# A change to a kernel

A Trainium2 kernel in Tile for eight cores. Each change is traced through the code before it is run; then its result is given, and at the end why.

## The inputs

From the reference program:

~~~python
kernel_name = 'mk_audio_tower_d1_tok_audfeat256_r4_dcadad'
~~~

The reference program's inputs, by name, type and shape, before any split over the cores:

~~~text
x: bfloat16 [32, 256, 128]
L0_tok_filt: bfloat16 [8, 128]
L0_tok_W_k: bfloat16 [1024, 64]
L0_tok_b_k: bfloat16 [64]
L0_attn_Wq: bfloat16 [64, 64]
L0_attn_bq: bfloat16 [64]
L0_attn_Wk: bfloat16 [64, 64]
L0_attn_bk: bfloat16 [64]
L0_attn_Wv: bfloat16 [64, 64]
L0_attn_bv: bfloat16 [64]
L0_attn_Wo: bfloat16 [64, 64]
L0_attn_bo: bfloat16 [64]
L0_ffn_Wg: bfloat16 [64, 8]
L0_ffn_bg: bfloat16 [8]
L0_ffn_bias: bfloat16 [8]
L0_ffn_W1: bfloat16 [8, 64, 128]
L0_ffn_b1: bfloat16 [8, 128]
L0_ffn_W2: bfloat16 [8, 128, 64]
L0_ffn_b2: bfloat16 [8, 64]
~~~

## The kernel

This version passes the check below.

~~~python
import concourse.bass as bass
import concourse.tile as tile
from concourse import mybir
from concourse.libnrt import (
    PhysicalAddress,
    get_dma_mask_from_physical,
    logical_to_physical_core_id,
)
F32 = mybir.dt.float32
BF16 = mybir.dt.bfloat16
ACT = mybir.ActivationFunctionType
ALU = mybir.AluOpType
AX = mybir.AxisListType
ENG = mybir.EngineType
R = 124
CORES = ("core_a", "core_b", "hbm")
def input_shard_spec():
    return {"x": (CORES, None, None)}
def kernel(tc: tile.TileContext, ins: dict, outs: list) -> None:
    nc = tc.nc
    out = outs[0]
    v, s, g, t = nc.vector, nc.scalar, nc.gpsimd, nc.tensor
    W = {k[3:]: a for k, a in ins.items() if k.startswith("L0_")}
    with (
        tc.sbuf_pool(name="cst", bufs=1) as cst,
        tc.sbuf_pool(name="wk", bufs=2) as wk,
        tc.psum_pool(name="pt", bufs=1) as pt,
        tc.psum_pool(name="ps", bufs=3) as ps,
        tc.psum_pool(name="pz", bufs=2) as pz,
        tc.psum_pool(name="py", bufs=2) as py,
    ):
        H = [dict(), dict()]
        xin = cst.tile([128, 2, 2, 256], BF16, name="xin")
        filt = cst.tile([8, 128], BF16, name="filt")
        wtok = cst.tile([128, 8, 64], BF16, name="wtok")
        bkb = cst.tile([128, 64], BF16, name="bkb")
        wqb = cst.tile([64, 65], BF16, name="wqb")
        wkb = cst.tile([64, 65], BF16, name="wkb")
        wvb = cst.tile([64, 65], BF16, name="wvb")
        wo = cst.tile([64, 64], BF16, name="wo")
        bob = cst.tile([128, 64], BF16, name="bob")
        ident = cst.tile([128, 128], BF16, name="ident")
        oinv = cst.tile([128, 128], BF16, name="oinv")
        ones = cst.tile([128, 128], BF16, name="ones")
        zero = cst.tile([128, 512], BF16, name="zero")
        eps = cst.tile([128, 1], F32, name="eps")
        xT = [cst.tile([128, 2, 2, 132], BF16, name=f"xT{h}") for h in range(2)]
        hna = [cst.tile([128, 4, 128], BF16, name=f"hna{i}") for i in range(4)]
        cpad = [cst.tile([128, 128], BF16, name=f"cpad{i}") for i in range(2)]
        aw = cst.tile([128, 128], BF16, name="aw")
        vow = cst.tile([128, 67], BF16, name="vow")
        w1 = cst.tile([128, 8, 128], BF16, name="w1")
        w2 = cst.tile([128, 8, 64], BF16, name="w2")
        wg = cst.tile([128, 8], BF16, name="wg")
        b2 = cst.tile([128, 4, 64], BF16, name="b2")
        tie = cst.tile([1, 8], BF16, name="tie")
        fT = cst.tile([128, 8], BF16, name="fT")
        wp = cst.tile([128, 8, 64], BF16, name="wp")
        warm = pz.tile([128, 512], F32, name="warm", tag="z")
        def keep_warm(n):
            for _ in range(n):
                t.matmul(warm[:], ones[:], zero[:], start=True, stop=True)
        def xpose(h):
            xp = (pz if h else pt).tile([128, 2, 2, 128], BF16, name="xp", tag="z" if h else "t")
            for b in range(2):
                for c in range(2):
                    t.transpose(xp[:, b, c, :], xin[:, h, b, c * 128 : c * 128 + 128], ident[:])
            H[h]["xp"] = xp
        def xevac(h):
            v.tensor_copy(xT[h][:, :, :, 0:128], H[h]["xp"][:])
        def scale_filter(a, b):
            v.tensor_tensor(
                wp[:, a:b], wtok[:, a:b], fT[:, a:b].unsqueeze(2).broadcast_to([128, b - a, 64]), op=ALU.mult
            )
        def conv(h):
            hp = ps.tile([128, 4, 64], F32, name="hp", tag="s")
            t.matmul(hp[:], oinv[:], bkb[:].unsqueeze(1).broadcast_to([128, 4, 64]), start=True, stop=False)
            for f in range(8):
                for b in range(2):
                    for c in range(2):
                        m = (c + f) // 2
                        t.matmul(
                            hp[:, 2 * b + c, :], xT[h][:, b, (c + f) % 2, m : m + 128], wp[:, f, :],
                            start=False, stop=(f, b, c) == (7, 1, 1),
                        )
            h1 = wk.tile([128, 4, 64], F32, name="h1")
            s.activation(h1[:], hp[:], ACT.Relu)
            H[h]["h1"] = h1
        def fold_o():
            woT_ps = ps.tile([64, 64], BF16, name="woT_ps", tag="s")
            t.transpose(woT_ps[:], wo[:], ident[0:64, 0:64])
            woT = cst.tile([64, 64], BF16, name="woT")
            s.copy(woT[:], woT_ps[:])
            return woT
        def fold_attn(woT):
            wps = ps.tile([65, 130], F32, name="wps", tag="s")
            t.matmul(wps[:, 0:64], wqb[:], wkb[:, 0:64], start=True, stop=True)
            t.matmul(wps[:, 64:128], wvb[:], woT[:], start=True, stop=True)
            t.matmul(wps[:, 128:129], wqb[:], ident[0:64, 0:1], start=True, stop=True)
            t.matmul(wps[:, 129:130], wkb[:], ident[0:64, 0:1], start=True, stop=True)
            s.copy(aw[0:65, 0:64], wps[:, 0:64])
            s.copy(vow[0:65, 0:64], wps[:, 64:128])
            s.copy(vow[0:65, 64:65], ident[0:65, 64:65])
            s.copy(vow[0:65, 65:67], wps[:, 128:130])
        def ln_stats(h, key):
            src = H[h][key]
            st = wk.tile([128, 4, 6], F32, name="st")
            mv = wk.tile([128, 4, 2], F32, name="mv")
            for k in range(4):
                v.bn_stats(st[:, k, :], src[:, k, :])
            for k in range(4):
                v.bn_aggr(mv[:, k, :], st[:, k, :])
            xc = wk.tile([128, 4, 64], F32, name="xc")
            g.tensor_tensor(xc[:], src[:], mv[:, :, 0:1].broadcast_to([128, 4, 64]), op=ALU.subtract)
            H[h]["mv"], H[h]["xc"] = mv, xc
        def ln_rstd(h):
            lv = wk.tile([128, 4], F32, name="lv")
            rstd = wk.tile([128, 4, 1], F32, name="rstd")
            s.activation(lv[:], H[h]["mv"][:, :, 1], ACT.Ln, bias=eps[:])
            s.activation(rstd[:, :, 0], lv[:], ACT.Exp, scale=-0.5)
            H[h]["rstd"] = rstd
        def ln_scale(h, idx):
            v.tensor_tensor(
                hna[idx][:, :, 0:64], H[h]["xc"][:], H[h]["rstd"][:].broadcast_to([128, 4, 64]), op=ALU.mult
            )
        def ln_T(h, idx):
            z = idx == 1
            tp = (pz if z else pt).tile([128, 4, 128], BF16, name="tp", tag="z" if z else "t")
            for k in range(4):
                t.transpose(tp[:, k, :], hna[idx][:, k, :], ident[:])
            H[h]["tp"] = tp
        def ln_evac(h):
            hT = wk.tile([128, 4, 128], BF16, name="hT", bufs=4)
            v.tensor_copy(hT[:], H[h]["tp"][:])
            H[h]["hT"] = hT
        def attn_g(h):
            gp = ps.tile([128, 4, 128], F32, name="gp", tag="s")
            t.matmul(gp[:], aw[:], H[h]["hT"][:], start=True, stop=True)
            gs = wk.tile([128, 4, 128], BF16, name="gs")
            s.copy(gs[:], gp[:])
            H[h]["gs"] = gs
        def attn_v(h, eng):
            vp = ps.tile([128, 4, 67], F32, name="vp", tag="s")
            for k in range(4):
                t.matmul(vp[:, k, :], H[h]["hT"][:, k, :], vow[:], start=True, stop=True)
            vo = wk.tile([128, 4, 67], BF16, name="vo")
            if eng == "v":
                v.tensor_copy(vo[:], vp[:])
            else:
                s.copy(vo[:], vp[:])
            H[h]["vo"] = vo
        def attn_res(h):
            hb = wk.tile([128, 4, 64], F32, name="hb")
            g.tensor_tensor(hb[:], H[h]["h1"][:], bob[:].unsqueeze(1).broadcast_to([128, 4, 64]), op=ALU.add)
            H[h]["hb"] = hb
        def attn_mask(h):
            ne = wk.tile([128, 4, 2], F32, name="ne")
            g.tensor_scalar(ne[:], H[h]["vo"][:, :, 65:67], 0.0, -1.0, op0=ALU.is_equal, op1=ALU.mult)
            g.tensor_scalar(ne[:], ne[:], 1.0, None, op0=ALU.add)
            mk = wk.tile([128, 4], F32, name="mk")
            g.tensor_tensor(mk[:], ne[:, :, 0], ne[:, :, 1], op=ALU.mult)
            H[h]["mk"] = mk
        def attn_s(h, b):
            hT, gs = H[h]["hT"], H[h]["gs"]
            sp = ps.tile([128, 2, 2, 128], F32, name="sp", tag="s")
            for c in range(2):
                t.matmul(sp[:, c], gs[:, 2 * b + c, :], hT[:, 2 * b : 2 * b + 2, :], start=True, stop=True)
            H[h]["sp", b] = sp
        def attn_max(h, b):
            nm = wk.tile([128, 2, 1], F32, name="nm")
            v.tensor_reduce(nm[:], H[h]["sp", b][:, :, :, 0:R], axis=AX.XY, op=ALU.max, negate=True)
            dg = wk.tile([128, 2, 128], BF16, name="dg", bufs=4)
            g.affine_select(
                out=dg[:], in_=nm[:].broadcast_to([128, 2, 128]), compare_op=ALU.is_equal,
                fill=0.0, base=0, pattern=[[0, 2], [-1, 128]], channel_multiplier=1,
            )
            H[h]["dg", b] = dg
        def attn_st(h, b):
            d = H[h]
            hT, gs = d["hT"], d["gs"]
            st = ps.tile([128, 2, 256], F32, name="stp", tag="s")
            t.matmul(st[:], ones[:], zero[:], start=True, stop=False)
            for c in range(2):
                t.matmul(st[:, c], hT[:, 2 * b + c, :], gs[:, 2 * b : 2 * b + 2, :], start=False, stop=False)
            d["st", b] = st
        def attn_exp(h, b):
            d = H[h]
            st = d["st", b]
            t.matmul(
                st[:], ones[:],
                d["dg", b][:].rearrange("p c m -> p (c m)").unsqueeze(1).broadcast_to([128, 2, 256]),
                start=False, stop=True,
            )
            pb = wk.tile([128, 2, 256], BF16, name="pb")
            s.activation(pb[:], st[:], ACT.Exp, scale=0.125)
            d["pb", b] = pb
        def attn_pv(h, b):
            d = H[h]
            if b == 0:
                d["po"] = py.tile([128, 4, 65], F32, name="po", tag="y")
            vo, po, pb = d["vo"], d["po"], d["pb", b]
            for c in range(2):
                for cc in range(2):
                    t.matmul(
                        po[:, 2 * b + c, :], pb[0:R, cc, c * 128 : c * 128 + 128],
                        vo[0:R, 2 * b + cc, 0:65], start=cc == 0, stop=cc == 1,
                    )
        def attn_norm(h):
            d = H[h]
            po = d["po"]
            rs = wk.tile([128, 4, 1], F32, name="rs")
            v.reciprocal(rs[:], po[:, :, 64:65])
            rm = wk.tile([128, 4, 1], F32, name="rm")
            v.tensor_tensor(rm[:, :, 0], rs[:, :, 0], d["mk"][:], op=ALU.mult)
            at = wk.tile([128, 4, 64], F32, name="at")
            v.tensor_tensor(at[:], po[:, :, 0:64], rm[:].broadcast_to([128, 4, 64]), op=ALU.mult)
            d["at"] = at
        def attn_add(h):
            h2 = wk.tile([128, 4, 64], F32, name="h2")
            v.tensor_tensor(h2[:], H[h]["at"][:], H[h]["hb"][:], op=ALU.add)
            H[h]["h2"] = h2
        def gate_logits(h):
            gp = ps.tile([128, 4, 8], F32, name="gate", tag="s")
            for k in range(4):
                t.matmul(gp[:, k, :], H[h]["hT"][:, k, :], wg[:], start=True, stop=True)
            gl = wk.tile([128, 4, 8], F32, name="gl")
            s.copy(gl[:], gp[:])
            H[h]["gl"] = gl
        def gate_max(h):
            gl = H[h]["gl"]
            m8 = wk.tile([128, 4, 8], F32, name="m8")
            for k in range(4):
                v.max(m8[:, k, :], gl[:, k, :])
            dl = wk.tile([128, 4, 9], F32, name="dl")
            g.tensor_tensor(dl[:, :, 8], m8[:, :, 1], m8[:, :, 0], op=ALU.subtract)
            g.tensor_tensor(dl[:, :, 0:8], gl[:], m8[:, :, 0:1].broadcast_to([128, 4, 8]), op=ALU.subtract)
            sl = wk.tile([128, 4, 8], F32, name="sl")
            g.tensor_tensor(sl[:], gl[:], m8[:, :, 1:2].broadcast_to([128, 4, 8]), op=ALU.subtract)
            g.tensor_scalar(sl[:], sl[:], 0.0, None, op0=ALU.is_ge)
            H[h]["dl"], H[h]["sl"] = dl, sl
        def gate_exp(h):
            ex = wk.tile([128, 4, 9], F32, name="ex")
            s.activation(ex[:], H[h]["dl"][:], ACT.Exp)
            rr = wk.tile([128, 4, 1], F32, name="rr")
            wu = wk.tile([128, 4, 8], F32, name="wu")
            g.tensor_scalar(rr[:], ex[:, :, 8:9], 1.0, None, op0=ALU.add)
            g.tensor_tensor(wu[:], ex[:, :, 0:8], H[h]["sl"][:], op=ALU.mult)
            H[h]["rr"], H[h]["wu"] = rr, wu
        def gate_w(h):
            rr = H[h]["rr"]
            v.reciprocal(rr[:], rr[:])
            cw = cpad[h][:, 0:32].rearrange("p (k e) -> p k e", k=4)
            g.tensor_tensor(cw, H[h]["wu"][:], rr[:].broadcast_to([128, 4, 8]), op=ALU.mult)
            H[h]["cw"] = cw
        def diag_c(h, k):
            dc = wk.tile([128, 8, 128], BF16, name="dc", bufs=4)
            g.affine_select(
                out=dc[:], in_=H[h]["cw"][:, k, :].unsqueeze(2).broadcast_to([128, 8, 128]),
                compare_op=ALU.is_equal, fill=0.0, base=0, pattern=[[0, 8], [-1, 128]], channel_multiplier=1,
            )
            H[h]["dc", k] = dc
        def gate_T(h):
            ct_ps = pt.tile([128, 128], BF16, name="ct_ps", tag="t")
            t.transpose(ct_ps[:], cpad[h][:], ident[:])
            ct = wk.tile([128, 128], BF16, name="ct")
            v.tensor_copy(ct[:], ct_ps[:])
            H[h]["ct"] = ct
            H[h]["ob"] = cst.tile([128, 4, 64], BF16, name=f"ob{h}")
        def hidden(h, e, eng):
            zp = pz.tile([128, 4, 128], F32, name="zp", tag="z")
            t.matmul(zp[:], w1[:, e, :], H[h]["hT"][:], start=True, stop=True)
            hd = wk.tile([128, 4, 128], BF16, name="hd", bufs=16)
            if eng == "v":
                v.tensor_scalar(hd[:], zp[:], 0.0, None, op0=ALU.max)
            else:
                s.activation(hd[:], zp[:], ACT.Relu)
            H[h]["hd", e] = hd
        def expert_out(h, k):
            d = H[h]
            yp = py.tile([128, 8, 64], F32, name="yp", tag="y")
            for e in range(8):
                t.matmul(yp[:, e, :], d["hd", e][:, k, :], w2[:, e, :], start=True, stop=True)
            cy = wk.tile([128, 8, 64], BF16, name="cy", bufs=4)
            if ("dc", k) in d:
                s.copy(cy[:], yp[:])
            else:
                v.tensor_tensor(
                    cy[:], yp[:], d["cw"][:, k, :].unsqueeze(2).broadcast_to([128, 8, 64]), op=ALU.mult
                )
            d["cy", k] = cy
        def combine(h, k):
            d = H[h]
            if k % 2 == 0:
                d["fp"] = ps.tile([128, 2, 64], F32, name="fp", tag="s")
                t.matmul(d["fp"][:], d["ct"][:], b2[:, k : k + 2, :], start=True, stop=False)
            fp = d["fp"]
            for e in range(8):
                lhs = d["dc", k][:, e, :] if ("dc", k) in d else ident[:]
                t.matmul(fp[:, k % 2, :], lhs, d["cy", k][:, e, :], start=False, stop=k % 2 == 1 and e == 7)
            if k % 2:
                v.tensor_tensor(d["ob"][:, k - 1 : k + 1], fp[:], d["h2"][:, k - 1 : k + 1], op=ALU.add)
        with tc.manual_schedule(engines={ENG.PE, ENG.DVE, ENG.Activation, ENG.Pool, ENG.SP}):
            xv = ins["x"][:, :, :].rearrange("(h b) (p c) d -> h p b (c d)", h=2, c=2)
            wkv = W["tok_W_k"][:, :].rearrange("(f d) k -> d f k", f=8)
            nc.sync.dma_start(out=filt[:], in_=W["tok_filt"][:, :])
            nc.scalar.dma_start(out=wtok[:, 0:4], in_=wkv[:, 0:4])
            nc.sync.dma_start(out=xin[:, 0], in_=xv[0])
            nc.scalar.dma_start(out=wtok[:, 4:8], in_=wkv[:, 4:8])
            nc.sync.dma_start(out=xin[:, 1], in_=xv[1])
            s.preload_act_table_set("natural_log_exp_and_others")
            v.memset(ones[:], 1.0)
            v.memset(zero[:], 0.0)
            g.affine_select(
                out=ident[:], in_=ones[:], compare_op=ALU.is_equal, fill=0.0, base=0,
                pattern=[[-1, 128]], channel_multiplier=1,
            )
            nc.gpsimd.dma_start(out=bkb[:], in_=W["tok_b_k"][:].unsqueeze(0).broadcast_to([128, 64]))
            for wt, b in ((wqb, "bq"), (wkb, "bk"), (wvb, "bv")):
                nc.gpsimd.dma_start(out=wt[:, 64:65], in_=W["attn_" + b][:].unsqueeze(1))
            nc.gpsimd.dma_start(out=bob[:], in_=W["attn_bo"][:].unsqueeze(0).broadcast_to([128, 64]))
            for wt, w in ((wqb, "Wq"), (wkb, "Wk"), (wo, "Wo"), (wvb, "Wv")):
                nc.sync.dma_start(out=wt[:, 0:64], in_=W["attn_" + w][:, :])
            keep_warm(3)
            v.memset(oinv[:], 1.0 / 128.0)
            v.memset(eps[:], 1e-5)
            for a in xT:
                v.memset(a[:, :, :, 128:132], 0.0)
            for a in hna[0:1]:
                v.memset(a[:, :, 64:67], 1.0)
                v.memset(a[:, :, 67:128], 0.0)
            v.memset(wg[:], 0.0)
            for e in range(8):
                v.memset(tie[:, e : e + 1], -e * 2.0**-20)
            fT_ps = ps.tile([128, 8], BF16, name="fT_ps", tag="s")
            t.transpose(fT_ps[:], filt[:], ident[0:8, 0:8])
            v.tensor_copy(fT[:], fT_ps[:])
            keep_warm(2)
            xpose(0)
            scale_filter(0, 4)
            xevac(0)
            xpose(1)
            scale_filter(4, 8)
            xevac(1)
            conv(0)
            woT = fold_o()
            conv(1)
            v.memset(aw[:], 0.0)
            v.memset(vow[:], 0.0)
            for a in hna[1:]:
                v.memset(a[:, :, 64:67], 1.0)
                v.memset(a[:, :, 67:128], 0.0)
            v.memset(w1[64:128], 0.0)
            v.memset(b2[:], 0.0)
            for a in cpad:
                v.memset(a[:, 32:128], 0.0)
            nc.sync.dma_start(out=wg[0:64], in_=W["ffn_Wg"][:, :])
            nc.gpsimd.dma_start(out=wg[64:65], in_=W["ffn_bg"][:].unsqueeze(0))
            nc.gpsimd.dma_start(out=wg[65:66], in_=W["ffn_bias"][:].unsqueeze(0))
            nc.gpsimd.dma_start(out=wg[66:67], in_=tie[:])
            nc.sync.dma_start(out=w1[0:64], in_=W["ffn_W1"][:, :, :].rearrange("e d h -> d e h"))
            nc.sync.dma_start(out=w1[64:65], in_=W["ffn_b1"][:, :].unsqueeze(0))
            nc.sync.dma_start(out=w2[:], in_=W["ffn_W2"][:, :, :].rearrange("e h d -> h e d"))
            for k in range(4):
                nc.sync.dma_start(out=b2[8 * k : 8 * k + 8, k, :], in_=W["ffn_b2"][:, :])
            ln_stats(0, "h1")
            fold_attn(woT)
            ln_rstd(0)
            ln_stats(1, "h1")
            ln_rstd(1)
            keep_warm(2)
            ln_scale(0, 0)
            ln_T(0, 0)
            ln_scale(1, 1)
            ln_T(1, 1)
            ln_evac(0)
            ln_evac(1)
            attn_res(0)
            attn_res(1)
            attn_g(0)
            attn_v(0, "v")
            attn_g(1)
            attn_s(0, 0)
            attn_max(0, 0)
            attn_s(0, 1)
            attn_max(0, 1)
            attn_v(1, "s")
            attn_mask(0)
            attn_st(0, 0)
            attn_exp(0, 0)
            attn_st(0, 1)
            attn_exp(0, 1)
            attn_s(1, 0)
            attn_max(1, 0)
            attn_pv(0, 0)
            attn_s(1, 1)
            attn_max(1, 1)
            attn_pv(0, 1)
            attn_mask(1)
            attn_norm(0)
            attn_add(0)
            attn_st(1, 0)
            attn_exp(1, 0)
            attn_st(1, 1)
            attn_exp(1, 1)
            ln_stats(0, "h2")
            ln_rstd(0)
            attn_pv(1, 0)
            attn_pv(1, 1)
            attn_norm(1)
            ln_scale(0, 2)
            ln_T(0, 2)
            attn_add(1)
            ln_evac(0)
            gate_logits(0)
            hidden(0, 0, "s")
            ln_stats(1, "h2")
            hidden(0, 1, "s")
            gate_max(0)
            hidden(0, 2, "s")
            ln_rstd(1)
            gate_exp(0)
            hidden(0, 3, "v")
            ln_scale(1, 3)
            hidden(0, 4, "s")
            gate_w(0)
            ln_T(1, 3)
            hidden(0, 5, "s")
            ln_evac(1)
            hidden(0, 6, "v")
            hidden(0, 7, "s")
            gate_T(0)
            gate_logits(1)
            expert_out(0, 0)
            hidden(1, 0, "s")
            gate_max(1)
            gate_exp(1)
            expert_out(0, 1)
            hidden(1, 1, "s")
            combine(0, 0)
            gate_w(1)
            diag_c(1, 1)
            expert_out(0, 2)
            hidden(1, 2, "s")
            hidden(1, 3, "s")
            combine(0, 1)
            diag_c(1, 3)
            expert_out(0, 3)
            hidden(1, 4, "s")
            hidden(1, 5, "s")
            combine(0, 2)
            gate_T(1)
            hidden(1, 6, "s")
            combine(0, 3)
            hidden(1, 7, "s")
            expert_out(1, 0)
            expert_out(1, 1)
            combine(1, 0)
            expert_out(1, 2)
            combine(1, 1)
            expert_out(1, 3)
            combine(1, 2)
            combine(1, 3)
        ov = out[:, :, :].rearrange("(r h b) (p c) d -> h p r b (c d)", h=2, b=2, c=2)
        of = out[:, :, :].rearrange("(r b) l d -> r (b l d)", b=4)
        B1 = 248 * 64
        pieces = [(0, 0, 2), (1, 0, 1), (1, 1, 2)]
        land = [nc.dram_tensor(f"land{i}", [7, (b1 - b0) * B1], BF16).ap() for i, (_, b0, b1) in enumerate(pieces)]
        src_ap = [H[h]["ob"][0:R, 2 * b0 : 2 * b1].rearrange("p (b c) d -> p b (c d)", c=2) for h, b0, b1 in pieces]
        with tc.collective(replica_groups=[list(range(8))], shared_outs=land, sems=3) as cc:
            for arm in tc.SwitchCoreId([ENG.Pool, ENG.SP]):
                r = arm.logical % 8
                if r:
                    dst = logical_to_physical_core_id(arm.logical - r, arm.node_id_4, trn_type="TRN2")
                    pd = PhysicalAddress.from_phys(dst, node_id=arm.node_id_4)
                    mask = get_dma_mask_from_physical(arm.pa.phys, dst)
                    for i, (h, b0, b1) in enumerate(pieces):
                        cc.remote_dma(
                            land[i][r - 1].rearrange("(b p e) -> p b e", b=b1 - b0, p=R), src_ap[i],
                            remote_sem=cc.sems[i], pid=pd.pnc, routing_id=pd.rid, dma_engine_mask=mask,
                        )
                else:
                    cc.wait_entry_barrier(synchronizes=land)
                    tot = 0
                    for q in range(1, 8):
                        src = logical_to_physical_core_id(arm.logical + q, arm.node_id_4, trn_type="TRN2")
                        tot += bin(get_dma_mask_from_physical(src, arm.pa.phys)).count("1")
                    for i, (h, b0, b1) in enumerate(pieces):
                        nc.sync.dma_start(out=ov[h][:, 0, b0:b1], in_=src_ap[i])
                        cc.wait_inc(cc.sems[i], tot, acquire=[land[i]])
                        o0, o1 = (2 * h + b0) * B1, (2 * h + b1) * B1
                        nc.sync.dma_start(
                            out=of[1:8, o0:o1].rearrange("r (p e) -> r p e", p=16 * (b1 - b0)),
                            in_=land[i].rearrange("r (p e) -> r p e", p=16 * (b1 - b0)),
                        )
~~~

## The check

Each version is built for the chip and then run in the instruction-level simulator with its race detector on. The run must end, and the outputs must be finite and agree with the reference within bounds. A version can fail by a data race, a semaphore race, a deadlock, NaN or inf, wrong values, a read of memory that it has not written, or a refusal by the build. The simulator fills memory that was never written with NaN and refuses most reads of bytes that still belong to an earlier tile. Tile gives a tile its slot at its first write; tiles of one tag take their slots in the order in which the code first writes them, while other ready work may be reordered; a deadlock over slots is found when the kernel is built. The race detector takes semaphore waits and drains, with what follows from them, as order. Queue order serves between TensorE's matmuls and transposes, except in the row-tile case below; on another engine it does not order a compute instruction's write after an earlier compute instruction's read, whatever the distance. It also counts as data races, when nothing orders them, two engines on one PSUM bank and 32-partition quadrant, reads included; two matmuls from different row tiles of one tiling mode into one bank and quadrant; and two Pool instructions in which different Q7 cores both read or both write the same 16 partitions, the cores being counted from each operand's start partition. A wait on an engine's compute instruction covers its earlier compute instructions. Most reads of SBUF or PSUM bytes last written under another tensor's name are refused, padding included.

## Change 1, to the kernel above

~~~diff
--- before.py
+++ after.py
@@ -25,8 +25,7 @@
         tc.sbuf_pool(name="cst", bufs=1) as cst,
         tc.sbuf_pool(name="wk", bufs=2) as wk,
         tc.psum_pool(name="pt", bufs=1) as pt,
-        tc.psum_pool(name="ps", bufs=3) as ps,
-        tc.psum_pool(name="pz", bufs=2) as pz,
+        tc.psum_pool(name="ps", bufs=5) as ps,
         tc.psum_pool(name="py", bufs=2) as py,
     ):
         H = [dict(), dict()]
@@ -56,12 +55,12 @@
         tie = cst.tile([1, 8], BF16, name="tie")
         fT = cst.tile([128, 8], BF16, name="fT")
         wp = cst.tile([128, 8, 64], BF16, name="wp")
-        warm = pz.tile([128, 512], F32, name="warm", tag="z")
         def keep_warm(n):
+            warm = ps.tile([128, 512], F32, name="warm", tag="s")
             for _ in range(n):
                 t.matmul(warm[:], ones[:], zero[:], start=True, stop=True)
         def xpose(h):
-            xp = (pz if h else pt).tile([128, 2, 2, 128], BF16, name="xp", tag="z" if h else "t")
+            xp = (ps if h else pt).tile([128, 2, 2, 128], BF16, name="xp", tag="s" if h else "t")
             for b in range(2):
                 for c in range(2):
                     t.transpose(xp[:, b, c, :], xin[:, h, b, c * 128 : c * 128 + 128], ident[:])
@@ -102,17 +101,20 @@
             s.copy(vow[0:65, 0:64], wps[:, 64:128])
             s.copy(vow[0:65, 64:65], ident[0:65, 64:65])
             s.copy(vow[0:65, 65:67], wps[:, 128:130])
-        def ln_stats(h, key):
-            src = H[h][key]
-            st = wk.tile([128, 4, 6], F32, name="st")
-            mv = wk.tile([128, 4, 2], F32, name="mv")
-            for k in range(4):
-                v.bn_stats(st[:, k, :], src[:, k, :])
-            for k in range(4):
-                v.bn_aggr(mv[:, k, :], st[:, k, :])
-            xc = wk.tile([128, 4, 64], F32, name="xc")
-            g.tensor_tensor(xc[:], src[:], mv[:, :, 0:1].broadcast_to([128, 4, 64]), op=ALU.subtract)
-            H[h]["mv"], H[h]["xc"] = mv, xc
+        def ln_stats(h, key, j):
+            d = H[h]
+            src = d[key]
+            if j == 0:
+                d["mv"] = wk.tile([128, 4, 2], F32, name="mv")
+                d["xc"] = wk.tile([128, 4, 64], F32, name="xc")
+            st = wk.tile([128, 2, 6], F32, name="st", bufs=4)
+            mv, xc = d["mv"], d["xc"]
+            for k in range(2):
+                v.bn_stats(st[:, k, :], src[:, 2 * j + k, :])
+            for k in range(2):
+                v.bn_aggr(mv[:, 2 * j + k, :], st[:, k, :])
+            q = slice(2 * j, 2 * j + 2)
+            g.tensor_tensor(xc[:, q], src[:, q], mv[:, q, 0:1].broadcast_to([128, 2, 64]), op=ALU.subtract)
         def ln_rstd(h):
             lv = wk.tile([128, 4], F32, name="lv")
             rstd = wk.tile([128, 4, 1], F32, name="rstd")
@@ -125,7 +127,7 @@
             )
         def ln_T(h, idx):
             z = idx == 1
-            tp = (pz if z else pt).tile([128, 4, 128], BF16, name="tp", tag="z" if z else "t")
+            tp = (ps if z else pt).tile([128, 4, 128], BF16, name="tp", tag="s" if z else "t")
             for k in range(4):
                 t.transpose(tp[:, k, :], hna[idx][:, k, :], ident[:])
             H[h]["tp"] = tp
@@ -140,14 +142,14 @@
             s.copy(gs[:], gp[:])
             H[h]["gs"] = gs
         def attn_v(h, eng):
-            vp = ps.tile([128, 4, 67], F32, name="vp", tag="s")
+            vp = ps.tile([128, 4, 68], F32, name="vp", tag="s")
             for k in range(4):
-                t.matmul(vp[:, k, :], H[h]["hT"][:, k, :], vow[:], start=True, stop=True)
+                t.matmul(vp[:, k, 0:67], H[h]["hT"][:, k, :], vow[:], start=True, stop=True)
             vo = wk.tile([128, 4, 67], BF16, name="vo")
             if eng == "v":
-                v.tensor_copy(vo[:], vp[:])
+                v.tensor_copy(vo[:], vp[:, :, 0:67])
             else:
-                s.copy(vo[:], vp[:])
+                s.copy(vo[:], vp[:, :, 0:67])
             H[h]["vo"] = vo
         def attn_res(h):
             hb = wk.tile([128, 4, 64], F32, name="hb")
@@ -267,7 +269,7 @@
             H[h]["ct"] = ct
             H[h]["ob"] = cst.tile([128, 4, 64], BF16, name=f"ob{h}")
         def hidden(h, e, eng):
-            zp = pz.tile([128, 4, 128], F32, name="zp", tag="z")
+            zp = ps.tile([128, 4, 128], F32, name="zp", tag="s")
             t.matmul(zp[:], w1[:, e, :], H[h]["hT"][:], start=True, stop=True)
             hd = wk.tile([128, 4, 128], BF16, name="hd", bufs=16)
             if eng == "v":
@@ -331,9 +333,20 @@
             v.memset(wg[:], 0.0)
             for e in range(8):
                 v.memset(tie[:, e : e + 1], -e * 2.0**-20)
+            v.memset(aw[:], 0.0)
+            v.memset(vow[:], 0.0)
             fT_ps = ps.tile([128, 8], BF16, name="fT_ps", tag="s")
             t.transpose(fT_ps[:], filt[:], ident[0:8, 0:8])
             v.tensor_copy(fT[:], fT_ps[:])
+            v.memset(b2[:], 0.0)
+            for a in hna[2:]:
+                v.memset(a[:, :, 64:67], 1.0)
+                v.memset(a[:, :, 67:128], 0.0)
+            for a in cpad:
+                v.memset(a[:, 32:128], 0.0)
+            for a in hna[1:2]:
+                v.memset(a[:, :, 64:67], 1.0)
+                v.memset(a[:, :, 67:128], 0.0)
             keep_warm(2)
             xpose(0)
             scale_filter(0, 4)
@@ -344,114 +357,113 @@
             conv(0)
             woT = fold_o()
             conv(1)
-            v.memset(aw[:], 0.0)
-            v.memset(vow[:], 0.0)
-            for a in hna[1:]:
-                v.memset(a[:, :, 64:67], 1.0)
-                v.memset(a[:, :, 67:128], 0.0)
-            v.memset(w1[64:128], 0.0)
-            v.memset(b2[:], 0.0)
-            for a in cpad:
-                v.memset(a[:, 32:128], 0.0)
             nc.sync.dma_start(out=wg[0:64], in_=W["ffn_Wg"][:, :])
             nc.gpsimd.dma_start(out=wg[64:65], in_=W["ffn_bg"][:].unsqueeze(0))
             nc.gpsimd.dma_start(out=wg[65:66], in_=W["ffn_bias"][:].unsqueeze(0))
             nc.gpsimd.dma_start(out=wg[66:67], in_=tie[:])
+            g.memset(w1[64:128], 0.0)
             nc.sync.dma_start(out=w1[0:64], in_=W["ffn_W1"][:, :, :].rearrange("e d h -> d e h"))
             nc.sync.dma_start(out=w1[64:65], in_=W["ffn_b1"][:, :].unsqueeze(0))
             nc.sync.dma_start(out=w2[:], in_=W["ffn_W2"][:, :, :].rearrange("e h d -> h e d"))
             for k in range(4):
                 nc.sync.dma_start(out=b2[8 * k : 8 * k + 8, k, :], in_=W["ffn_b2"][:, :])
-            ln_stats(0, "h1")
+            ln_stats(0, "h1", 0)
+            ln_stats(0, "h1", 1)
             fold_attn(woT)
             ln_rstd(0)
-            ln_stats(1, "h1")
-            ln_rstd(1)
+            ln_stats(1, "h1", 0)
             keep_warm(2)
             ln_scale(0, 0)
             ln_T(0, 0)
+            ln_stats(1, "h1", 1)
+            ln_rstd(1)
+            ln_evac(0)
+            keep_warm(1)
+            attn_g(0)
+            attn_v(0, "s")
             ln_scale(1, 1)
             ln_T(1, 1)
-            ln_evac(0)
             ln_evac(1)
             attn_res(0)
-            attn_res(1)
-            attn_g(0)
-            attn_v(0, "v")
-            attn_g(1)
             attn_s(0, 0)
             attn_max(0, 0)
             attn_s(0, 1)
             attn_max(0, 1)
+            attn_g(1)
             attn_v(1, "s")
-            attn_mask(0)
             attn_st(0, 0)
             attn_exp(0, 0)
+            attn_s(1, 0)
+            attn_max(1, 0)
             attn_st(0, 1)
             attn_exp(0, 1)
-            attn_s(1, 0)
-            attn_max(1, 0)
+            attn_mask(0)
+            attn_s(1, 1)
             attn_pv(0, 0)
-            attn_s(1, 1)
             attn_max(1, 1)
+            attn_st(1, 0)
             attn_pv(0, 1)
-            attn_mask(1)
             attn_norm(0)
+            attn_exp(1, 0)
             attn_add(0)
-            attn_st(1, 0)
-            attn_exp(1, 0)
             attn_st(1, 1)
             attn_exp(1, 1)
-            ln_stats(0, "h2")
+            ln_stats(0, "h2", 0)
+            ln_stats(0, "h2", 1)
+            attn_res(1)
+            attn_mask(1)
             ln_rstd(0)
             attn_pv(1, 0)
             attn_pv(1, 1)
             attn_norm(1)
             ln_scale(0, 2)
+            keep_warm(2)
             ln_T(0, 2)
             attn_add(1)
+            ln_stats(1, "h2", 0)
             ln_evac(0)
             gate_logits(0)
             hidden(0, 0, "s")
-            ln_stats(1, "h2")
+            ln_stats(1, "h2", 1)
             hidden(0, 1, "s")
             gate_max(0)
+            ln_rstd(1)
             hidden(0, 2, "s")
-            ln_rstd(1)
+            hidden(0, 3, "v")
             gate_exp(0)
-            hidden(0, 3, "v")
             ln_scale(1, 3)
             hidden(0, 4, "s")
+            ln_T(1, 3)
             gate_w(0)
-            ln_T(1, 3)
-            hidden(0, 5, "s")
             ln_evac(1)
-            hidden(0, 6, "v")
+            diag_c(0, 3)
+            hidden(0, 5, "v")
+            hidden(0, 6, "s")
             hidden(0, 7, "s")
             gate_T(0)
             gate_logits(1)
             expert_out(0, 0)
             hidden(1, 0, "s")
             gate_max(1)
+            expert_out(0, 1)
             gate_exp(1)
-            expert_out(0, 1)
             hidden(1, 1, "s")
             combine(0, 0)
             gate_w(1)
             diag_c(1, 1)
             expert_out(0, 2)
             hidden(1, 2, "s")
+            combine(0, 1)
+            expert_out(0, 3)
             hidden(1, 3, "s")
-            combine(0, 1)
+            gate_T(1)
+            hidden(1, 4, "v")
+            combine(0, 2)
             diag_c(1, 3)
-            expert_out(0, 3)
-            hidden(1, 4, "s")
             hidden(1, 5, "s")
-            combine(0, 2)
-            gate_T(1)
+            combine(0, 3)
             hidden(1, 6, "s")
-            combine(0, 3)
-            hidden(1, 7, "s")
+            hidden(1, 7, "v")
             expert_out(1, 0)
             expert_out(1, 1)
             combine(1, 0)
@@ -488,7 +500,8 @@
                         nc.sync.dma_start(out=ov[h][:, 0, b0:b1], in_=src_ap[i])
                         cc.wait_inc(cc.sems[i], tot, acquire=[land[i]])
                         o0, o1 = (2 * h + b0) * B1, (2 * h + b1) * B1
-                        nc.sync.dma_start(
-                            out=of[1:8, o0:o1].rearrange("r (p e) -> r p e", p=16 * (b1 - b0)),
-                            in_=land[i].rearrange("r (p e) -> r p e", p=16 * (b1 - b0)),
-                        )
+                        for b in range(b0, b1):
+                            nc.sync.dma_start(
+                                out=of[1:8, (2 * h + b) * B1 : (2 * h + b + 1) * B1].rearrange("r (p e) -> r p e", p=16),
+                                in_=land[i][:, (b - b0) * B1 : (b - b0 + 1) * B1].rearrange("r (p e) -> r p e", p=16),
+                            )
~~~

### Trace

1. Hunks in the diff's order.
- Pool `pz` (2 banks) goes; `ps` rises from 3 to 5.
- `warm` becomes a tag "s" tile per `keep_warm` call; `xp` for h=1, `tp` for idx 1 and `zp` move to tag "s".
- `ln_stats` is split into halves j=0,1; `st` is [128,2,6] with 4 buffers, while `mv` and `xc` are made at j=0.
- `vp` widens to [128,4,68], with 67 columns used.
- The memsets of `aw`, `vow`, `b2`, `hna[1:]` and `cpad` move earlier on Vector; `w1[64:128]` moves from `v.memset` to `g.memset`.
- The phase list is reordered, `diag_c(0, 3)` is added, and `hidden` engines change.
- The final DRAM copy becomes one DMA per b.

2. PSUM space: `pt` 1 + `ps` 5 + `py` 2 = 8 banks, the 8 that the Trainium skill gives per partition. The largest "s" tile is [128,512] F32 = 2048 bytes, one bank. `vp` takes 4·68·4 = 1088 bytes. The space fits.

3. Can tag "s" deadlock with five slots? First writes run warm, fT_ps, warm, xp, hp, woT_ps, hp, wps, warm, warm, gp, vp, tp, sp, sp, gp, vp, stp, and so on. `warm` has no reader, so it ends on PE itself. `xp` is released by `xevac(1)` before `conv(0)` is written in the code. In the middle, `sp(1,1)` is live across `attn_pv(0, 0)` until `attn_max(1, 1)`, and `stp(1,0)` is live until `attn_exp(1, 0)`. Late on, `fp` from `combine(0, 0)` is live across one `zp` to `combine(0, 1)`, and `fp` from `combine(0, 2)` across `hidden(1, 5)` to `combine(0, 3)`. Fewer than five are live each time, so an older tile whose accesses all precede in the code is available. No cycle forms.

4. Other rotating tags. `py` holds two: po(0) is finished by `attn_norm(0)` and po(1) by `attn_norm(1)`, before any `yp`. `pt` holds one: `tp(0,2)` is evacuated by `ln_evac(0)` before `ln_T(1, 3)`, and that tile by `ln_evac(1)` before `gate_T(0)`. `pb` has two: `pb(1,0)` follows `attn_pv(0, 0)`, and `pb(1,1)` follows `attn_pv(0, 1)`. `hd` has 16 tiles in 16 slots, and `dc` 3 in 4. `cy(1,0)` takes the slot of `cy(0,0)`, read in `combine(0, 0)` earlier.

5. Are the `ln_stats` halves complete before use? For h=1 on "h1", j=0 fills `mv[:, 0:2]` and `xc[:, 0:2]`, j=1 fills the other two, and `ln_rstd(1)` and `ln_scale(1, 1)` come after both. For "h2", `ln_stats(1, "h2", 1)` precedes `ln_rstd(1)`. Shapes are [128,2,64] on all three operands. The third `mv`/`xc` pair reuses the first, whose readers `ln_rstd(0)` and `ln_scale(0, 0)` are earlier. Sound.

6. Is any initialisation late? `aw` and `vow` are zeroed before `fold_attn` writes them; `hna[1]` before `ln_T(1, 1)`; `b2` before its four DMAs; `cpad[:, 32:128]` before `gate_T`. Column 67 of `vp` is neither written nor read, because both evacuations take `vp[:, :, 0:67]`.

7. `diag_c(0, 3)` follows `gate_w(0)`, so `cw` exists. `expert_out(0, 3)` then finds `("dc", 3)` and copies raw `yp`; `combine(0, 3)` multiplies by the diagonal. The weight is applied once. `attn_res(1)` and `attn_mask(1)` precede `attn_norm(1)` and `attn_add(1)`. Values stay right.

8. Final DMA: for piece 0, b=0 copies [0, 15872) and b=1 copies [15872, 31744) of `land[0]`, with 15872 = 16·992. For pieces 1 and 2 `b - b0` is 0. Both DMAs follow `cc.wait_inc(..., acquire=[land[i]])` on SP. Destinations are disjoint.

9. `g.memset(w1[64:128], 0.0)`: Pool may write SBUF, and `w1[64:65]` is loaded by SP after a dependency on this memset. The operand starts at partition 64, though. By the check's count from the operand's start, core 0 writes 64–79, core 1 writes 80–95, core 2 writes 96–111 and core 3 writes 112–127. The other Pool compute instructions start at partition 0, where core 4 writes 64–79 through core 7 at 112–127.

10. Does something order the memset against its Pool neighbours? The next compute instruction is the one in `ln_stats(0, "h1", 0)`: `g.tensor_tensor(xc[:, q], src[:, q], ...)`, writing partitions 0–127. It waits on `bn_aggr` from Vector and on `h1` from ScalarE. Neither depends on the memset: `h1` comes from `conv(0)`, and `bn_aggr` from `h1`. The only printed dependants of the memset are the SP load of `w1[64:65]` and later the matmuls of `hidden`, far behind. `xc` shares no bytes with `w1`, so no data dependency gives a semaphore wait.

11. Does Pool's own queue close it? The Trainium skill's GPSIMD page says consecutive Pool instructions are not a barrier between Q7 cores; a core starts its share of the next instruction while others may still write. So core 0 writing 64–79 for `w1` and core 4 writing 64–79 for `xc` have no order. The check counts that as a data race whether or not bytes coincide, since it includes two reads. On the other side, the `ident` `affine_select` also writes 64–79 with core 4; of the Pool DMAs between, those into `wg` wait on Vector memsets that do not follow `ident`, and the others wait on no memset. That pair looks open too. The passing code kept this memset on Vector, where no Q7 core is involved.

12. Weighing: slots, initialisation, shapes and DRAM indices hold. The unordered Pool pair around `g.memset(w1[64:128], 0.0)` is present on every schedule, because the manual order fixes the neighbours and no wait connects them. The remaining doubt is whether an unseen drain separates them. The forecast is a data race between Q7 cores.

Verdict before the run: it fails with a data race (chance of passing: 17 in 100).

### Result

The version passed the check.

## Why change 1 passed

A near version was refused by the build:

~~~text
AssertionError: matmul output must be fp32 out.dtype=bfloat16
~~~

From that version to this one (the hunks that bear on the fault; 6 others are left out):

~~~diff
--- before.py
+++ after.py
@@ -102,15 +102,18 @@
             s.copy(vow[0:65, 64:65], ident[0:65, 64:65])
             s.copy(vow[0:65, 65:67], wps[:, 128:130])
-        def ln_stats(h, key):
-            src = H[h][key]
-            st = wk.tile([128, 4, 6], F32, name="st")
-            mv = wk.tile([128, 4, 2], F32, name="mv")
-            for k in range(4):
-                v.bn_stats(st[:, k, :], src[:, k, :])
-            for k in range(4):
-                v.bn_aggr(mv[:, k, :], st[:, k, :])
-            xc = wk.tile([128, 4, 64], F32, name="xc")
-            g.tensor_tensor(xc[:], src[:], mv[:, :, 0:1].broadcast_to([128, 4, 64]), op=ALU.subtract)
-            H[h]["mv"], H[h]["xc"] = mv, xc
+        def ln_stats(h, key, j):
+            d = H[h]
+            src = d[key]
+            if j == 0:
+                d["mv"] = wk.tile([128, 4, 2], F32, name="mv")
+                d["xc"] = wk.tile([128, 4, 64], F32, name="xc")
+            st = wk.tile([128, 2, 6], F32, name="st", bufs=4)
+            mv, xc = d["mv"], d["xc"]
+            for k in range(2):
+                v.bn_stats(st[:, k, :], src[:, 2 * j + k, :])
+            for k in range(2):
+                v.bn_aggr(mv[:, 2 * j + k, :], st[:, k, :])
+            q = slice(2 * j, 2 * j + 2)
+            g.tensor_tensor(xc[:, q], src[:, q], mv[:, q, 0:1].broadcast_to([128, 2, 64]), op=ALU.subtract)
         def ln_rstd(h):
             lv = wk.tile([128, 4], F32, name="lv")
@@ -134,5 +137,5 @@
             H[h]["hT"] = hT
         def attn_g(h):
-            gp = ps.tile([128, 4, 128], BF16, name="gp", tag="s")
+            gp = ps.tile([128, 4, 128], F32, name="gp", tag="s")
             t.matmul(gp[:], aw[:], H[h]["hT"][:], start=True, stop=True)
             gs = wk.tile([128, 4, 128], BF16, name="gs")
@@ -140,5 +143,5 @@
             H[h]["gs"] = gs
         def attn_v(h, eng):
-            vp = ps.tile([128, 4, 68], BF16, name="vp", tag="s")
+            vp = ps.tile([128, 4, 68], F32, name="vp", tag="s")
             for k in range(4):
                 t.matmul(vp[:, k, 0:67], H[h]["hT"][:, k, :], vow[:], start=True, stop=True)
@@ -267,5 +270,5 @@
             H[h]["ob"] = cst.tile([128, 4, 64], BF16, name=f"ob{h}")
         def hidden(h, e, eng):
-            zp = ps.tile([128, 4, 128], BF16, name="zp", tag="s")
+            zp = ps.tile([128, 4, 128], F32, name="zp", tag="s")
             t.matmul(zp[:], w1[:, e, :], H[h]["hT"][:], start=True, stop=True)
             hd = wk.tile([128, 4, 128], BF16, name="hd", bufs=16)
@@ -277,5 +280,5 @@
         def expert_out(h, k):
             d = H[h]
-            yp = py.tile([128, 8, 64], BF16, name="yp", tag="y")
+            yp = py.tile([128, 8, 64], F32, name="yp", tag="y")
             for e in range(8):
                 t.matmul(yp[:, e, :], d["hd", e][:, k, :], w2[:, e, :], start=True, stop=True)
@@ -344,17 +358,9 @@
             woT = fold_o()
             conv(1)
-            v.memset(aw[:], 0.0)
-            v.memset(vow[:], 0.0)
-            for a in hna[1:]:
-                v.memset(a[:, :, 64:67], 1.0)
-                v.memset(a[:, :, 67:128], 0.0)
-            v.memset(w1[64:128], 0.0)
-            v.memset(b2[:], 0.0)
-            for a in cpad:
-                v.memset(a[:, 32:128], 0.0)
             nc.sync.dma_start(out=wg[0:64], in_=W["ffn_Wg"][:, :])
             nc.gpsimd.dma_start(out=wg[64:65], in_=W["ffn_bg"][:].unsqueeze(0))
             nc.gpsimd.dma_start(out=wg[65:66], in_=W["ffn_bias"][:].unsqueeze(0))
             nc.gpsimd.dma_start(out=wg[66:67], in_=tie[:])
+            g.memset(w1[64:128], 0.0)
             nc.sync.dma_start(out=w1[0:64], in_=W["ffn_W1"][:, :, :].rearrange("e d h -> d e h"))
             nc.sync.dma_start(out=w1[64:65], in_=W["ffn_b1"][:, :].unsqueeze(0))
~~~

The near version broke on dtype: `gp`, `vp`, `zp` and `yp` were `BF16` tiles written by `t.matmul`. The message says "matmul output must be fp32", and the PSUM page agrees: on trn2 a matmul writes fp32, and only transposes keep the input dtype. Restoring `F32` in those four tiles clears the refusal; `attn_g` is likely met first. Change 1 rewrites `vp` and `zp` and keeps them `F32`. `xp` and `tp` in the shared tag stay `BF16` legally, since `t.transpose` writes them. Eight banks still hold everything: 1 + 5 + 2.

The other exposed place is `g.memset(w1[64:128], 0.0)`. Counted from partition 64, Q7 core 0 writes 64–79, which core 4 writes in the `ident` select before it and the `xc` subtract after it. The hazard is real on trn2. No printed data dependency orders these pairs, yet the detector reported none. Tile generates every semaphore, so a wait it placed between the Pool instructions is the likely closer; the generated waits were not shown, so this is inferred. In the earlier passing kernel `v.memset(w1[64:128], 0.0)` ran on Vector, so the question did not arise.

The trace in hindsight. The forecast was wrong. Steps 10 to 12 are where it went wrong. Step 10 took "no data dependency gives a semaphore wait" from the absence of shared bytes, and step 12 called the race "present on every schedule". That assumed Tile orders Pool instructions by data alone. The kernel writes no semaphores of its own for its compute, so the missing wait in the source could not establish a missing wait in the build; step 12 admitted "an unseen drain" as a doubt, then put only 17 on a pass. The core count in step 9 is right.

No step checked matmul output dtypes against the fp32 rule, the fault of the near version. Step 2 came closest, summing bytes only; `vp = ps.tile([128, 4, 68], F32, name="vp", tag="s")` and the `zp` tile show it met. The slot order of step 3, the halves of step 5 and the 15872-element pieces of step 8 recount correctly.

To carry over. When matmul tiles in PSUM are retagged or resized, check that each stays fp32 and only transposes are bf16. When a memset moves to Pool at a nonzero start partition, count its cores, but do not call a Tile kernel's pair unordered merely because the source shows no data dependency.
